# A change to a kernel

A Trainium2 kernel in raw Bass. Each change is traced through the code before it is run; then its result is given, and at the end why.

## The inputs

From the reference program:

~~~python
kernel_name = 'mk_vit_tower_d2_tok_img768_r4_d709d2'
~~~

The reference program's inputs, by name, type and shape:

~~~text
x: float32 [64, 3, 64, 64]
L0_tok_gamma: float32 [3840]
L0_tok_beta: float32 [3840]
L0_tok_W: float32 [3840, 192]
L0_tok_b: float32 [192]
L0_attn_qkv_w: float32 [576, 192]
L0_attn_qkv_b: float32 [576]
L0_attn_out_w: float32 [192, 192]
L0_attn_out_b: float32 [192]
L0_ffn_router_w: float32 [192, 8]
L0_ffn_router_b: float32 [8]
L0_ffn_w1: float32 [8, 192, 288]
L0_ffn_b1: float32 [8, 288]
L0_ffn_w2: float32 [8, 288, 192]
L0_ffn_b2: float32 [8, 192]
L1_attn_ln1_w: float32 [192]
L1_attn_ln1_b: float32 [192]
L1_attn_ln2_w: float32 [192]
L1_attn_ln2_b: float32 [192]
L1_attn_decay: float32 [192]
L1_attn_first: float32 [192]
L1_attn_Wk_a: float32 [192, 192]
L1_attn_Wv_a: float32 [192, 192]
L1_attn_Wr_a: float32 [192, 192]
L1_attn_Wo_a: float32 [192, 192]
L1_attn_Wk_f: float32 [768, 192]
L1_attn_Wv_f: float32 [192, 768]
L1_attn_Wr_f: float32 [192, 192]
L1_ffn_Wg: float32 [8, 192]
L1_ffn_bg: float32 [8]
L1_ffn_Wqkv: float32 [576, 192]
L1_ffn_bqkv: float32 [576]
L1_ffn_Wproj: float32 [192, 192]
L1_ffn_bproj: float32 [192]
L1_ffn_A: float32 [8, 16, 192]
L1_ffn_ba: float32 [8, 16]
L1_ffn_Bm: float32 [8, 576, 16]
L1_ffn_bb: float32 [8, 576]
~~~

## The kernel

This version passes the check below. Parts that the changes do not touch are left out, as marked.

~~~python
from contextlib import ExitStack
import numpy as np
import concourse.bass as bass
from concourse import mybir
F32 = mybir.dt.float32
F16 = mybir.dt.float16
ALU = mybir.AluOpType
ACT = mybir.ActivationFunctionType
AX = mybir.AxisListType.X
P = 128
C = 192
CB = C - P
SEQ = 16
NT = 8
TOK = NT * P
# ... lines 16 to 20 left out
E = 8
# ... lines 22 to 65 left out
class Fills:
    def __init__(self):
        self.bank, self.before, self.done, self.release = {}, {}, {}, {}
        self.latest, self.count, self.total = {}, {}, 0
    def add(self, name, bank=None, by=None, at=None, counted=True):
        if bank is None:
            bank = self.total % 8
        self.bank[name] = bank
        self.before[name] = self.latest.get(bank)
        self.latest[bank] = name
        by = by or f"bank_free{bank}"
        self.count[by] = at or self.count.get(by, 0) + 1
        self.release[name] = (by, self.count[by])
        if counted:
            self.total += 1
            self.done[name] = self.total
def plan_fills():
    f = Fills()
    def gated(hf):
        f.add(("ce", hf))
        f.add(("la", hf), by="hw_ready", at=2 * hf + 1)
    f.add("beta")
    for t in range(NT + 1):
        if t < NT:
            f.add(("tokT", t, 0))
            f.add(("tokT", t, 1), by="tokx_ready")
        if t:
            f.add(("tok", t - 1))
    def norm(phase, pairs=range(4)):
        for pr in pairs:
            if phase.startswith("mix"):
                f.add(("x", phase, pr), by="xf_ready")
# ... lines 98 to 106 stand in the diff
                for s in SLOTS:
                    f.add(("qkv", a, hf, s[0]), by="qkv_ready")
            elif step in ("values0", "values1"):
                for g in range(4):
                    f.add(("va", a, hf, int(step[-1]), g), by="v_dve_ready" if g % 2 == 0 else "v_act_ready")
                for g in range(2):
                    f.add(("vb", a, hf, int(step[-1]), g), by="v_act_ready")
            else:
                for pr in range(2):
                    f.add((step, a, hf, pr), by={"st": "st_ready", "pt": "pt_ready", "ot": "ot_ready"}.get(step))
    norm("attn0")
    attention(0)
    for u in range(UNITS + 1):
        if u < UNITS:
            for n, _, _ in unit_chunks(u):
                f.add(("h", n), bank=n % 4, by="gelu_ready")
            if u == 0:
                f.add(("x", "moe", 2), bank=4, by="x_ready", at=7)
                f.add(("x", "moe", 3), bank=5, by="x_ready", at=8)
# ... lines 126 to 135 left out
    norm("mix1", (0, 1))
    for n in "kvr":
        f.add((n, 0), by="kvr_ready")
    norm("mix1", (2, 3))
# ... lines 140 to 142 left out
    for pr in range(4):
        f.add(("wo", pr))
    norm("mix2", (0, 1))
    for m in range(6):
        f.add(("kf", 0, m), by="relu_ready")
    norm("mix2", (2, 3))
    for pr in range(2):
        f.add(("r", 0, pr), by="tanh_ready")
    for m in range(6):
        f.add(("kf", 1, m), by="relu_ready")
    for pr in range(2):
        f.add(("kv", 0, pr))
    for pr in range(2):
        f.add(("r", 1, pr), by="tanh_ready")
    for pr in range(2):
# ... lines 158 to 170 stand in the diff
def build(nc, tok_x, tok_w, tok_wh, tok_g, tok_bt, tok_b, early, moe1, moe2, moe_b2, late, full, cols, rows, consts,
          out):
    f = plan_fills()
    with ExitStack() as ctx:
        def sb(name, shape, dt=F32):
            return ctx.enter_context(nc.sbuf_tensor(name, shape, dt))
        def sem(name):
            return ctx.enter_context(nc.semaphore(name))
        H = sb("H", [P, NT, C])
        K = sb("K", [P, K_N])
        col = sb("col", [P, C_N])
# ... lines 182 to 191 left out
        mv = sb("mv", [P, NT, 2])
        ve = sb("ve", [P, NT])
        rstd = sb("rstd", [P, NT])
        xn = sb("xn", [P, NT // 2, 2 * P])
        X_hi = sb("X_hi", [P, NT, 2, P], F16)
        X_lo = sb("X_lo", [P, NT, P], F16)
        gat = sb("gat", [P, 6, NT, E])
        gsum = sb("gsum", [P, 4, NT])
# ... lines 200 to 208 left out
        RW = 3 * BW
        R = sb("R", [P, 14 * RW])
        Q = sb("Q", [P, 6144])
# ... lines 212 to 214 left out
        Z = T[:, 0:NT * C].rearrange("p (t n) -> p t n", t=NT)
        raw_w = T[:, 0:5760].rearrange("p (k s n) -> p k s n", k=6, s=5)
        raw_wh = T[:, 5760:6144].rearrange("p (k n) -> p k n", k=2)
        tok_in = [R[:, 8192 + 960 * i:8192 + 960 * (i + 1)] for i in range(3)]
        tx_n = [R[:, 1024 * i:1024 * i + 1024] for i in range(2)]
        tx_hi = [R[:, 2048 + 512 * i:2560 + 512 * i].bitcast(F16).rearrange("p (k n) -> p k n", k=8) for i in range(2)]
        tx_lo = [R[:, 3072 + 512 * i:3584 + 512 * i].bitcast(F16).rearrange("p (k n) -> p k n", k=8) for i in range(2)]
        wf = R[:, 4096:4096 + 1536].rearrange("p (k n) -> p k n", k=8)
        wt_hi = R[:, 5632:6400].bitcast(F16).rearrange("p (k n) -> p k n", k=8)
        wt_lo = R[:, 6400:7168].bitcast(F16).rearrange("p (k n) -> p k n", k=8)
        gbt = R[:, 7168:7168 + 64]
        raw_early = R[:, 12416:12416 + 2 * EARLY_N].rearrange("p (k n) -> p k n", k=2)
        KAbd = R[:, 0:4096].bitcast(F16).rearrange("p (l s n) -> p l s n", l=2, s=SH)
        KVBbd = R[:, 4096:6144].bitcast(F16).rearrange("p (l s n) -> p l s n", l=2, s=SH)
        VAbd = R[:, 6144:10240].bitcast(F16).rearrange("p (l s n) -> p l s n", l=2, s=SH)
        VA = R[:, 12288:16384].bitcast(F16).rearrange("p (l s n) -> p l s n", l=2, s=SH)
        VB = R[:, 10240:12288].bitcast(F16).rearrange("p (l s n) -> p l s n", l=2, s=SH)
# ... lines 232 to 235 left out
        m1a = R[:, 16384:16384 + M1].bitcast(F16).rearrange("p (l n) -> p l n", l=2)
        m1b = R[:, 16384 + M1:16384 + 2 * M1].bitcast(F16).rearrange("p (l n) -> p l n", l=2)
        m2 = sb("m2", [P, 2, NCH * C], F16)
        def qv(at, n):
            return Q[:, at:at + n].bitcast(F16)
        pairs = {"QA": qv(0, 512), "KA": qv(512, 512), "VA": qv(1024, 512), "KVB": qv(1536, 512), "QB": qv(2048, 512)}
        pairs = {k: v.rearrange("p (l n) -> p l n", l=2) for k, v in pairs.items()}
        ST = Q[:, 2560:3584].rearrange("p (r t k n) -> p r t k n", r=2, t=2, k=2)
        SM = Q[:, 3584:4352].rearrange("p (r h j) -> p r h j", r=2, j=SEQ)
        PT = Q[:, 4352:5376].bitcast(F16).rearrange("p (l t k n) -> p l t k n", l=2, t=4, k=2)
# ... lines 246 to 253 stand in the diff
        ctT = Q[0:E, 4608:5632]
        sy_ah = Q[:, 0:512].bitcast(F16)
        sy_al = Q[:, 512:1024].bitcast(F16)
        sy_bh = Q[:, 1024:1280].bitcast(F16)
        sy_bl = Q[:, 1280:1536].bitcast(F16)
        sy_hi = (sy_ah[:, 0:HALF], sy_bh, sy_ah[:, HALF:TOK])
        sy_lo = (sy_al[:, 0:HALF], sy_bl, sy_al[:, HALF:TOK])
        kfr = [Q[:, 1536 + 512 * i:2048 + 512 * i] for i in range(2)]
        kfs = [R[:, 512 * i:512 + 512 * i] for i in range(2)]
        kfh = Q[:, 3072:4608].bitcast(F16).rearrange("p (m n) -> p m n", m=6)
        kfl = Q[:, 4608:6144].bitcast(F16).rearrange("p (m n) -> p m n", m=6)
        kfh = (kfh, R[:, 8192:9728].bitcast(F16).rearrange("p (m n) -> p m n", m=6))
        kfl = (kfl, R[:, 9728:11264].bitcast(F16).rearrange("p (m n) -> p m n", m=6))
        tr_ = R[:, 2048:2048 + 4 * 2 * C].rearrange("p (r n) -> p r n", r=4)
        uu = R[:, 6144:6144 + 4 * C].rearrange("p (r n) -> p r n", r=2)
        xt_f = {n: v.rearrange("p (r t k n) -> p r t k n", r=4, t=2, k=2)
                for n, v in (("mix1", Q[:, 0:2048]), ("mix2", R[:, 4096:6144]))}
        EV = Q[:, 2048:2048 + 3 * HALF]
        crep1 = R[:, 19456:20480].rearrange("p (t n) -> p t n", t=NT)
        ceF = R[:, 16384:17408]
        hwF = R[:, 17408:17920]
        hw_hi = R[:, 17920:18432].bitcast(F16)
        hw_lo = R[:, 18432:18944].bitcast(F16)
        cstack = R[:, 18944:19456].bitcast(F16)
        r_ = [R[:, RW * i:RW * (i + 1)] for i in range(14)]
# ... lines 279 to 281 left out
        loaded = {n: sem("in_" + n) for n in ("consts", "cols", "tokw", "tokg", "early", "moe", "late", "full", "b2")}
        x_in = [sem(f"x_in{i}") for i in range(3)]
        out_done = sem("out_done")
        psum_filled = sem("psum_filled")
# ... lines 286 to 288 left out
        dve_step = sem("dve_step")
        act_step = sem("act_step")
# ... lines 291 to 335 left out
        h_ready = sem("h_ready")
# ... lines 337 to 360 left out
        NM, NL, N1 = len(moe_pieces), len(late_pieces), 2 * M1 // 576
        @block.sync
        def _(sp):
# ... lines 364 to 377 left out
            for t in range(3, NT):
# ... lines 379 to 382 left out
            sp.dma_start(T[:, 0:2 * M1], moe1).then_inc(loaded["moe"], 16)
            sp.wait_ge(wlo, N1)
            sp.dma_start(raw_m2, moe2).then_inc(loaded["moe"], 16)
            sp.wait_ge(wlo, NM)
            sp.dma_start(T[:, 0:2 * LATE_N], late).then_inc(loaded["late"], 16)
            sp.wait_ge(wlo, NM + 2 * len(late_cuts))
            sp.dma_start(raw_f, full).then_inc(loaded["full"], 16)
            for pr in range(4):
                sp.wait_ge(h_ready, pr + 1)
                sp.dma_start(out[:, 2 * pr:2 * pr + 2, :], H[:, 2 * pr:2 * pr + 2, :]).then_inc(out_done, 16)
            sp.wait_ge(out_done, 4 * 16)
        @block.gpsimd
        def _(pool):
# ... lines 396 to 409 left out
            for t in range(NT):
                one_over_std(n, t)
                n += 1
            for t in range(NT):
                one_over_std(n, t)
                n += 1
            for i, (raw, hi, lo, _) in enumerate(moe_pieces):
                low_part(i, raw, hi, lo)
            for t in range(NT):
                one_over_std(n, t)
                n += 1
            for i, (raw, hi, lo, _) in enumerate(late_pieces):
                low_part(NM + i, raw, hi, lo)
            pool.wait_ge(wlo, NM + NL)
            nc.gpsimd.tensor_copy(fullp[64:64 + E, 0, FW + 576:FULL_N],
                                  fullp[64:64 + E, 1, FW + 576:FULL_N]).then_inc(wlo, 1)
            pool.wait_ge(wlo, NM + NL + 1)
# ... lines 427 to 467 left out
            for phase in range(2):
                for t in range(NT):
# ... lines 470 to 472 left out
        def _(act):
# ... lines 474 to 484 left out
            for t in range(NT):
# ... lines 486 to 501 left out
            def x_high(phase, pairs_=range(4)):
                for pr in pairs_:
                    name = ("x", phase, pr)
                    filled(name)
                    nc.scalar.activation(X_hi[:, 2 * pr:2 * pr + 2],
                                         bank(name).rearrange("p (t k n) -> p t k n", t=2, k=2),
                                         ACT.Copy).then_inc(hi_ready, 1)
                    hn[0] += 1
            def x_high_affine(phase, pairs_):
                for pr in pairs_:
                    act.wait_ge(xf_ready, xf[0] + 1)
                    xf[0] += 1
                    nc.scalar.activation(X_hi[:, 2 * pr:2 * pr + 2], xt_f[phase][:, pr], ACT.Copy).then_inc(hi_ready, 1)
# ... lines 515 to 521 stand in the diff
                        name = ("va", a, hf, hl, g)
                        filled(name)
                        nc.scalar.activation(VA[:, hl, 8 * g:8 * g + 8, :],
                                             bank(name).bitcast(F16).rearrange("p (s n) -> p s n", s=8),
                                             ACT.Copy).then_inc(v_act_ready, 1)
                    for g in range(2):
                        name = ("vb", a, hf, hl, g)
                        filled(name)
# ... lines 530 to 536 stand in the diff
                        n0 = 2 * a + hf
                        if n0:
                            act.wait_ge(bd_ready, 3 * n0)
                        for i, (s, o, m) in enumerate(SLOTS):
                            name = ("qkv", a, hf, s)
                            filled(name)
                            nc.scalar.activation(pairs[s][0:m, 0, :], bank(name)[0:m], ACT.Identity,
                                                 bias=col16[0:m, cb + i:cb + i + 1]).then_inc(hi_ready, 1)
                            hn[0] += 1
                    elif step == "st":
                        for pr in range(2):
                            name = ("st", a, hf, pr)
# ... lines 549 to 553 left out
                    elif step in ("values0", "values1"):
                        values(hf, int(step[-1]))
                    elif step == "s":
                        for pr in range(2):
                            act.wait_ge(smax_ready, 2 * (2 * a + hf) + pr + 1)
                            nc.scalar.activation(SM[:, pr], SM[:, pr], ACT.Exp).then_inc(exp_ready, 1)
                    elif step in ("pt", "ot"):
                        for pr in range(2):
                            name = (step, a, hf, pr)
                            filled(name)
                            v = bank(name).rearrange("p (t k n) -> p t k n", t=2, k=2)
                            d = PT[:, 0] if step == "pt" else O_hi
                            nc.scalar.activation(d[:, 2 * pr:2 * pr + 2, 0], v[:, :, 0], ACT.Copy).then_inc(act_step, 1)
                            ast[0] += 1
# ... lines 568 to 587 stand in the diff
            lp = [0]
            def late_high():
                if lp[0] < NL:
                    if lp[0] == 0:
                        act.wait_ge(loaded["late"], 16)
                    if lp[0] == 2 * len(late_cuts):
                        act.wait_ge(loaded["full"], 16)
                    high_part(*late_pieces[lp[0]])
                    lp[0] += 1
            for u in range(UNITS):
                for n, c, slot in unit_chunks(u):
# ... lines 599 to 618 left out
            while lp[0] < NL:
# ... lines 620 to 679 left out
            def gate_exp(hf):
                act.wait_ge(gmax_ready, 2 + hf)
                ts = slice(4 * hf, 4 * hf + 4)
                nc.scalar.activation(gat[:, 1, ts], gat[:, 1, ts], ACT.Exp).then_inc(exp_ready, 1)
            def gated(hf):
                sl = slice(HALF * hf, HALF * (hf + 1))
                name = ("ce", hf)
                filled(name)
                nc.scalar.activation(ceF[:, sl], bank(name), ACT.Copy).then_inc(ce_ready, 1)
                nc.scalar.activation(cstack[0:E, sl], bank(name)[0:E], ACT.Copy).then_inc(act_step, 1)
                nc.scalar.activation(cstack[64:64 + E, sl], bank(name)[0:E], ACT.Copy).then_inc(hi_ready, 1)
                ast[0] += 1
                act.wait_ge(hw_ready, 2 * hf + 1)
                nc.scalar.activation(hw_hi[:, sl], hwF, ACT.Copy).then_inc(hi_ready, 1)
# ... lines 694 to 703 stand in the diff
            chain = [0]
            hn = [0]
            nn = [0]
            ev = [0]
            def link(ins):
                ins.then_inc(dve_step, 1)
                chain[0] += 1
                dve.wait_ge(dve_step, chain[0])
            def filled(name):
                dve.wait_ge(psum_filled, f.done[name])
            def released(name):
# ... lines 715 to 722 left out
            def tok_stats(t):
                dve.wait_ge(x_in[t % 3], 16 * (t // 3 + 1))
                a = 0
                for i, (n, _) in enumerate(GROUPS):
# ... lines 727 to 753 left out
            def tok_out(t):
                name = ("tok", t)
                filled(name)
                V.scalar_tensor_tensor(H[:, t], bank(name)[:, 0:C], 1.0 / WS, tokb[:], ALU.mult,
# ... lines 758 to 794 left out
            nn[0] = NT
# ... lines 796 to 809 left out
            def x_fill(k):
                return f.done[("x", PHASES[k // NT], k % NT // 2)]
            xc = [0]
            def norm_tiles(src, ready=None, tiles=range(NT)):
                last = None
                for t in range(tiles[0], tiles[-1] + 2):
                    if t in tiles:
                        if ready:
                            ready(t)
                        now = ln_stats(t, src)
                    if last:
                        ln_norm(t - 1, src, last, xc[0])
                        xc[0] += 1
                    last = now
            def norm_twice(hf, k):
# ... lines 825 to 827 left out
                if 1 <= k < 5:
                    t = 4 * hf + k - 1
                    dve.wait_ge(rstd_ready, first[k - 1])
                    link(V.tensor_scalar(Z[:, t], H[:, t], mv[:, t, 0:1], rstd[:, t:t + 1], ALU.subtract, ALU.mult))
                    second[k - 1] = ln_stats(t, Z)
                if k < 4:
                    first[k] = ln_stats(4 * hf + k, H)
            first, second = {}, {}
            def x_low(phase, pairs_=range(4)):
                for pr in pairs_:
                    name = ("x", phase, pr)
                    next_high()
                    b = bank(name).rearrange("p (t k n) -> p t k n", t=2, k=2)
                    V.tensor_tensor(X_lo[:, 2 * pr:2 * pr + 2], b[:, :, 0], X_hi[:, 2 * pr:2 * pr + 2, 0], ALU.subtract)
                    V.tensor_tensor(X_hi[64:P, 2 * pr:2 * pr + 2, 1], b[64:P, :, 1], X_hi[64:P, 2 * pr:2 * pr + 2, 1],
                                    ALU.subtract).then_inc(x_ready, 1)
# ... lines 844 to 850 left out
                    V.tensor_scalar(xt_f[phase][:, pr, :, 0], b[:, :, 0], col[:, wa:wa + 1], col[:, ba:ba + 1],
                                    ALU.mult, ALU.add).then_inc(dve_step, 1)
                    chain[0] += 1
                    V.tensor_scalar(xt_f[phase][:, pr, :, 1], b[:, :, 1], col[:, wb:wb + 1], col[:, bb:bb + 1],
                                    ALU.mult, ALU.add).then_inc(xf_ready, 1)
            def x_affine_low(phase, pairs_):
                for pr in pairs_:
                    next_high()
                    x = xt_f[phase]
                    V.tensor_tensor(X_lo[:, 2 * pr:2 * pr + 2], x[:, pr, :, 0], X_hi[:, 2 * pr:2 * pr + 2, 0],
# ... lines 861 to 867 stand in the diff
                    name = ("qkv", a, hf, s)
                    next_high()
                    V.scalar_tensor_tensor(pairs[s][0:m, 1, :], bank(name)[0:m], col16[0:m, cb + i:cb + i + 1],
                                           pairs[s][0:m, 0, :], ALU.add, ALU.subtract).then_inc(qkv_ready, 1)
                def spread(hf, i):
                    dst, src, nh, mask = ((KAbd, "KA", HA, K_HM), (VAbd, "VA", HA, K_HM), (KVBbd, "KVB", HB, K_HMB))[i - 1]
                    dve.wait_ge(qkv_ready, 5 * (2 * a + hf) + i + 1)
                    for l in range(2):
                        v = dst[:, l].rearrange("p s (h j) -> p s h j", h=nh)
                        w = pairs[src][:, l].rearrange("p (s j) -> p s j", j=SEQ)
                        for h in range(nh):
                            ins = V.tensor_scalar(v[:, :, h], w, K[:, mask + h:mask + h + 1], None, ALU.mult)
                    ins.then_inc(bd_ready, 1)
# ... lines 881 to 908 left out
                def low_rows(hf, step):
                    for pr in range(2):
                        name = (step, a, hf, pr)
                        next_high()
                        v = bank(name).rearrange("p (t k n) -> p t k n", t=2, k=2)
                        sl = slice(2 * pr, 2 * pr + 2)
                        if step == "pt":
                            V.tensor_tensor(PT[:, 1, sl, 0], v[:, :, 0], PT[:, 0, sl, 0], ALU.subtract)
                            V.tensor_tensor(PT[0:CB, 1, sl, 1], v[0:CB, :, 1], PT[0:CB, 0, sl, 1],
                                            ALU.subtract).then_inc(pt_ready, 1)
                        else:
                            V.tensor_tensor(O_lo[:, sl], v[:, :, 0], O_hi[:, sl, 0], ALU.subtract)
                            V.tensor_tensor(O_hi[64:P, sl, 1], v[0:CB, :, 1], O_hi[0:CB, sl, 1],
                                            ALU.subtract).then_inc(ot_ready, 1)
                def project(hf):
                    for pr in range(2):
                        name = ("pj", a, hf, pr)
                        filled(name)
                        t = 4 * hf + 2 * pr
                        V.scalar_tensor_tensor(H[:, t:t + 2],
                                               bank(name)[:, 0:2 * C].rearrange("p (t n) -> p t n", t=2),
                                               1.0 / (WS * WS), H[:, t:t + 2], ALU.mult,
                                               ALU.add).then_inc(bank_free[f.bank[name]], 1)
                        released(name)
                        after_pair(2 * hf + pr)
                def probabilities(hf):
                    values(hf, 0)
                    softmax_in(hf, 0)
                    softmax_in(hf, 1)
# ... lines 938 to 968 stand in the diff
                filled(name)
                lg = bank(name)[:, 0:nt * E].rearrange("p (t e) -> p t e", t=nt)
                g = gat[:, :, tiles]
                V.tensor_scalar(g[:, 0], lg, 1.0 / WS, None, ALU.mult).then_inc(bank_free[f.bank[name]], 1)
                released(name)
                small = [P, nt, E]
                link(V.tensor_reduce(gsum[:, 0, tiles], g[:, 0], AX, ALU.max))
                V.tensor_tensor(g[:, 1], g[:, 0], gsum[:, 0, tiles][:, :, None].broadcast_to(small),
                                ALU.subtract).then_inc(gmax_ready, 1)
                dve.wait_ge(exp_ready, en[0] + 1)
                en[0] += 1
                link(V.tensor_reduce(gsum[:, 1, tiles], g[:, 1], AX, ALU.add))
                link(V.reciprocal(gsum[:, 2, tiles], gsum[:, 1, tiles]))
                link(V.tensor_tensor(g[:, 2], g[:, 1], gsum[:, 2, tiles][:, :, None].broadcast_to(small), ALU.mult))
                full4 = [P, nt, E, E]
# ... lines 984 to 990 stand in the diff
                link(V.tensor_tensor(equal, equal, greater, ALU.add))
                link(V.tensor_reduce(g[:, 3], equal, AX, ALU.add))
                link(V.scalar_tensor_tensor(g[:, 4], g[:, 3], 1.5, g[:, 2], ALU.is_lt, ALU.mult))
                if twice:
                    link(V.tensor_scalar(g[:, 5], g[:, 4], 2.0, None, ALU.mult))
            norm_now = []
            tok_stats(2)
            for t in range(NT):
                if t + 2 < NT:
                    tok_norm(t + 2)
                if t + 3 < NT:
                    tok_stats(t + 3)
                if t + 1 < NT:
                    tok_low(t + 1)
# ... lines 1005 to 1012 stand in the diff
            link(V.tensor_scalar(b2s[:], b2s[:], WS, None, ALU.mult))
            gates("router0", slice(0, NT), False)
            V.tensor_scalar(gat[:, 5], gat[:, 4], 1.0 / WS, None, ALU.mult).then_inc(gate_ready, 1)
            dve.wait_ge(gate_ready, 1)
            for u in range(UNITS + 1):
                if u < UNITS:
                    for n, _, slot in unit_chunks(u):
                        dve.wait_ge(gelu_ready, n + 1)
                        V.tensor_tensor(hgl[slot], ge[n % 3], hgh[slot], ALU.subtract).then_inc(hp_ready, 1)
                if u:
                    hf, e = divmod(u - 1, E)
                    for pr in range(2):
# ... lines 1025 to 1028 left out
                        for j in range(2):
                            t = 4 * hf + 2 * pr + j
                            ins = V.scalar_tensor_tensor(H[:, t], bank(name)[:, C * j:C * j + C], gat[:, 5, t, e:e + 1],
                                                         H[:, t], ALU.mult, ALU.add)
                        ins.then_inc(bank_free[f.bank[name]], 1)
                    if e == E - 1:
                        for pr in range(2):
# ... lines 1036 to 1039 left out
                            V.scalar_tensor_tensor(H[:, t:t + 2],
                                                   bank(name)[:, 0:2 * C].rearrange("p (t n) -> p t n", t=2), 1.0 / WS,
                                                   H[:, t:t + 2], ALU.mult, ALU.add).then_inc(bank_free[f.bank[name]], 1)
# ... lines 1043 to 1123 left out
            norm_tiles(Z, wo_out, range(0, 4))
            x_affine("mix2", (0, 1))
            norm_tiles(Z, wo_out, range(4, 8))
# ... lines 1127 to 1139 left out
            def ffn_out(hf):
                for pr in range(2):
# ... lines 1142 to 1150 left out
                    link(V.tensor_tensor(H[:, t:t + 2], H[:, t:t + 2], Z[:, t:t + 2], ALU.add))
# ... lines 1152 to 1154 left out
            norm_tiles(H, tiles=range(0, 4))
            ffn_out(1)
            link(V.memset(cstack[0:96, :], 0.0))
            def gates_by_rank(hf):
                tiles = slice(4 * hf, 4 * hf + 4)
                gates(("router1", hf), tiles, True)
                V.tensor_copy(crep1[:, tiles].rearrange("p t (r e) -> p t r e", e=E),
                              gat[:, 5, tiles][:, :, None, :].broadcast_to([P, 4, 16, E])).then_inc(gate_ready, 1)
            def gated(hf):
                sl = slice(HALF * hf, HALF * (hf + 1))
                name = ("ce", hf)
                next_high()
                V.tensor_tensor(cstack[32:32 + E, sl], bank(name)[0:E], cstack[0:E, sl],
                                ALU.subtract).then_inc(bank_free[f.bank[name]], 1)
                name = ("la", hf)
                filled(name)
                dve.wait_ge(ce_ready, hf + 1)
                if hf:
                    dve.wait_ge(hw_ready, 2)
                V.scalar_tensor_tensor(hwF, bank(name), col16[:, C_BA:C_BA + 1], ceF[:, sl], ALU.add,
                                       ALU.mult).then_inc(hw_ready, 1)
                next_high()
# ... lines 1177 to 1187 stand in the diff
            def free(name):
                if f.before[name]:
                    by, count = f.release[f.before[name]]
                    pe.wait_ge(readers[by], count)
            def mm(o, w, x, start, stop):
                return T_.matmul(o, w, x, start=start, stop=stop, skip_group_check=True)
            ident = K[:, K_ID:K_ID + P]
            pe.wait_ge(loaded["consts"], 16)
            pe.wait_ge(loaded["tokg"], 32)
            pe.wait_ge(loaded["tokw"], 16 * 7)
            def beta():
# ... lines 1199 to 1231 left out
            for t in range(NT + 1):
                if t < NT:
# ... lines 1234 to 1237 left out
            def turn(phase, pairs_=range(4)):
                for pr in pairs_:
                    name = ("x", phase, pr)
                    free(name)
                    for j in range(2):
                        xc[0] += 1
                        pe.wait_ge(xn_ready, xc[0])
                        t = 2 * pr + j
                        for k in range(2):
                            last = T_.transpose(bank(name)[:, 256 * j + P * k:256 * j + P * k + P],
                                                xn[:, t % 4, P * k:P * k + P], ident)
                    last.then_inc(psum_filled, 1)
# ... lines 1250 to 1269 left out
            def attention(a, x_pairs, before):
                wa, wb = (early_a, early_b) if a == 0 else (late_a, late_b)
                def qkv(hf):
# ... lines 1273 to 1275 left out
                    for i, (s, o, m) in enumerate(SLOTS):
                        name = ("qkv", a, hf, s)
# ... lines 1278 to 1285 left out
                def scores(hf):
# ... lines 1287 to 1290 left out
                    for pr in range(2):
                        name = ("st", a, hf, pr)
# ... lines 1293 to 1332 left out
                def turn_probabilities(hf):
                    for pr in range(2):
                        name = ("pt", a, hf, pr)
# ... lines 1336 to 1343 left out
                def outputs(hf):
# ... lines 1345 to 1347 left out
                    for pr in range(2):
                        name = ("ot", a, hf, pr)
# ... lines 1350 to 1362 left out
                            last = mm(o, VB[0:CB, 1, g], PT[0:CB, 0, t, 1, q], False, True)
                        last.then_inc(psum_filled, 1)
                def project(hf):
                    c1 = EARLY["out0"] if a == 0 else LATE["proj"]
                    for pr in range(2):
                        name = ("pj", a, hf, pr)
                        free(name)
                        pe.wait_ge(ot_ready, 2 * (2 * a + hf) + pr + 1)
                        for j in range(2):
                            t = 2 * pr + j
# ... lines 1373 to 1379 stand in the diff
                        qkv(hf)
                    elif step == "st":
                        scores(hf)
                    elif step in ("values0", "values1"):
                        values(hf, int(step[-1]))
                    elif step == "s":
                        turn_scores(hf)
                    elif step == "pt":
                        turn_probabilities(hf)
                    elif step == "ot":
                        outputs(hf)
                    else:
                        project(hf)
            def router(name, tiles, wa, wb, at, bias):
                free(name)
                for i, t in enumerate(tiles):
# ... lines 1396 to 1398 left out
            turn("attn0")
            pe.wait_ge(wearly, 4)
            pe.wait_ge(cols_ready, 10)
            attention(0, 2, {("pj", 1): lambda: turn("moe", (0, 1))})
            pe.wait_ge(x_ready, 6)
            pe.wait_ge(wlo, NM)
            for u in range(UNITS + 1):
                if u < UNITS:
                    for n, c, _ in unit_chunks(u):
                        free(("h", n))
                        by_rows(bank(("h", n)), m1a, m1b, P * c, P, u // E).then_inc(psum_filled, 1)
                if u == 0:
                    turn("moe", (2, 3))
                    pe.wait_ge(x_ready, 8)
                    router("router0", range(NT), early_a, early_b, EARLY["router"], R_RT)
# ... lines 1414 to 1447 left out
            pe.wait_ge(wlo, NM + NL + 1)
# ... lines 1449 to 1459 left out
            turn("mix1", (0, 1))
            pe.wait_ge(x_ready, 10)
            kvr(0)
            turn("mix1", (2, 3))
# ... lines 1464 to 1513 left out
            turn("mix2", (0, 1))
            pe.wait_ge(x_ready, 14)
            ffn_keys(0)
            turn("mix2", (2, 3))
# ... lines 1518 to 1521 left out
            receptance(1)
            ffn_values(1)
            def gated(hf):
                name = ("ce", hf)
                free(name)
                pe.wait_ge(gate_ready, 2 + hf)
                for i in range(4):
                    last = T_.transpose(bank(name)[:, P * i:P * i + P], crep1[:, 4 * hf + i], ident)
                last.then_inc(psum_filled, 1)
                name = ("la", hf)
# ... lines 1532 to 1543 stand in the diff
        for j in range(-1, 17):
            a, b = i in (-1, 16), j in (-1, 16)
            if a and b:
                continue
            where = halo if a or b else (corner, edge, inner)[2 - (i in (0, 15)) - (j in (0, 15))]
            where += [(i, j, c) for c in range(3)]
    return inner + edge + corner + halo
def _weight_rows(order):
    rows = np.full((FEAT, 5), PDIM)
    for n, (i, j, c) in enumerate(order):
        for s, (di, dj) in enumerate(((0, 0), (0, 1), (0, -1), (1, 0), (-1, 0))):
# ... lines 1555 to 1558 left out
def _constants():
# ... lines 1560 to 1566 left out
    k[:, K_BNW:K_BNW + 30] = [x for _, w in GROUPS for x in (w, 1, w) * 2]
    k[:, K_TRI:K_TRI + E * E] = (np.arange(E)[None, :] < np.arange(E)[:, None]).reshape(-1)
    return k
def kernel(**inputs):
# ... lines 1571 to 1579 left out
    tok_x = tok.reshape(NT, P, FEAT)
# ... lines 1581 to 1586 left out
    def spread(v):
        z = np.concatenate([v, np.zeros(1, f32)])
        a = z[rows[:PIX]].reshape(6, P, 5).transpose(1, 0, 2).reshape(P, 30)
        b = z[live].reshape(2, P).T.copy()
        return a, b
    ga, gb = spread(g["L0_tok_gamma"])
    gb[64:, 1] = gb[:64, 1]
    ba, bb = spread(g["L0_tok_beta"])
# ... lines 1595 to 1638 left out
    args.append(nc.dram_tensor("out", (P, NT, C), F32, kind="ExternalOutput").ap())
# ... lines 1640 to 1642 left out
~~~

## The check

Each version is built for the chip and then run in the instruction-level simulator with its race detector on. The run must end, and the outputs must be finite and agree with the reference within bounds. A version can fail by a data race, a semaphore race, a deadlock, NaN or inf, wrong values, a read of memory that it has not written, or a refusal by the build. The simulator fills memory that was never written with NaN and refuses most reads of bytes that still belong to an earlier tile.

## Change 1, to the kernel above

~~~diff
--- before.py
+++ after.py
@@ -98,9 +98,13 @@
             else:
                 f.add(("x", phase, pr), by="x_ready", at=4 * PHASES.index(phase) + pr + 1)
     def attention(a):
-        for step, hf in ATTENTION_ORDER:
+        for step, hf in ATTENTION_ORDER[a]:
             if a == 1 and (step, hf) == ("qkv", 1):
                 gated(1)
+            if a == 1 and (step, hf) == ("st", 0):
+                norm("attn1", (2, 3))
+            if a == 1 and (step, hf) == ("ot", 0):
+                f.add(("router1", 1))
             if a == 0 and (step, hf) == ("pj", 1):
                 norm("moe", (0, 1))
             if step == "qkv":
@@ -158,13 +162,14 @@
         f.add(("kv", 1, pr))
     norm("attn1", (0, 1))
     f.add(("router1", 0))
-    norm("attn1", (2, 3))
-    f.add(("router1", 1))
     gated(0)
     attention(1)
     return f
-ATTENTION_ORDER = (("qkv", 0), ("st", 0), ("values0", 0), ("s", 0), ("values1", 0), ("qkv", 1), ("pt", 0), ("ot", 0),
-                   ("st", 1), ("pj", 0), ("values0", 1), ("s", 1), ("values1", 1), ("pt", 1), ("ot", 1), ("pj", 1))
+ATTENTION_ORDER = (
+    (("qkv", 0), ("st", 0), ("values0", 0), ("s", 0), ("values1", 0), ("qkv", 1), ("pt", 0), ("ot", 0),
+     ("st", 1), ("pj", 0), ("values0", 1), ("s", 1), ("values1", 1), ("pt", 1), ("ot", 1), ("pj", 1)),
+    (("qkv", 0), ("st", 0), ("values0", 0), ("s", 0), ("values1", 0), ("pt", 0), ("ot", 0), ("qkv", 1),
+     ("pj", 0), ("st", 1), ("values0", 1), ("s", 1), ("values1", 1), ("pt", 1), ("ot", 1), ("pj", 1)))
 RECURRENCE_ORDER = (("maxima", 0), ("maxima", 1), ("states", 0), ("maxima", 2), ("states", 1), ("sums", 0),
                     ("states", 2), ("sums", 1), ("outputs", 0), ("sums", 2), ("outputs", 1), ("outputs", 2))
 PHASES = ("attn0", "moe", "mix1", "mix2", "attn1")
@@ -246,8 +251,7 @@
         O_hi = Q[:, 5376:5888].bitcast(F16).rearrange("p (t k n) -> p t k n", t=4, k=2)
         O_lo = Q[:, 5888:6144].bitcast(F16).rearrange("p (t n) -> p t n", t=4)
         smx = sb("smx", [P, 2, 3, 2 * NH])
-        rk = Q[:, 5120:5632].rearrange("p (t e f) -> p t e f", t=NT, e=E)
-        rk2 = Q[:, 5632:6144].rearrange("p (t e f) -> p t e f", t=NT, e=E)
+        ranks = [v.rearrange("p (l t e f) -> p l t e f", l=2, t=NT, e=E) for v in (Q[:, 5120:6144], R[:, 20480:21504])]
         ge = [Q[:, 512 * i:512 * i + 512] for i in range(3)]
         hgh = [Q[:, 1536 + 512 * i:1792 + 512 * i].bitcast(F16) for i in range(6)]
         hgl = [Q[:, 1792 + 512 * i:2048 + 512 * i].bitcast(F16) for i in range(6)]
@@ -515,7 +519,7 @@
                     hn[0] += 1
             xf = [0]
             ev = [0]
-            def attention(a, before, spare=lambda: None):
+            def attention(a, before, spare=lambda step: None):
                 cb = C_QB0 if a == 0 else C_QB1
                 def values(hf, hl):
                     for g in (1, 3):
@@ -530,7 +534,7 @@
                         nc.scalar.activation(VB[0:CB, hl, 16 * g:16 * g + 16, :],
                                              bank(name)[0:CB].bitcast(F16).rearrange("p (s n) -> p s n", s=16),
                                              ACT.Copy).then_inc(v_act_ready, 1)
-                for step, hf in ATTENTION_ORDER:
+                for step, hf in ATTENTION_ORDER[a]:
                     if (step, hf) in before:
                         before[step, hf]()
                     if step == "qkv":
@@ -568,20 +572,19 @@
                             nc.scalar.activation(d[0:CB, 2 * pr:2 * pr + 2, 1], v[0:CB, :, 1],
                                                  ACT.Copy).then_inc(hi_ready, 1)
                             hn[0] += 1
-                    if step != "pj":
-                        spare()
+                    spare((step, hf))
             x_high("attn0")
             mp = [0]
-            def moe_high():
-                for _ in range(2):
+            spare_pieces = {("qkv", 0): 3, ("qkv", 1): 3, ("ot", 0): 2, ("st", 1): 1, ("values1", 1): 2, ("pt", 1): 2,
+                            ("ot", 1): 1}
+            def moe_high(step):
+                for _ in range(spare_pieces.get(step, 0)):
                     if mp[0] < NM:
                         if mp[0] in (0, N1):
                             act.wait_ge(loaded["moe"], 16 if mp[0] == 0 else 32)
                         high_part(*moe_pieces[mp[0]])
                         mp[0] += 1
             attention(0, {("pj", 1): lambda: x_high("moe", (0, 1))}, moe_high)
-            while mp[0] < NM:
-                moe_high()
             x_high("moe", (2, 3))
             act.wait_ge(gmax_ready, 1)
             nc.scalar.activation(gat[:, 1], gat[:, 1], ACT.Exp).then_inc(exp_ready, 1)
@@ -694,10 +697,9 @@
                 hn[0] += 2
             x_high("attn1", (0, 1))
             gate_exp(0)
-            x_high("attn1", (2, 3))
             gated(0)
-            gate_exp(1)
-            attention(1, {("qkv", 1): lambda: gated(1)})
+            attention(1, {("st", 0): lambda: x_high("attn1", (2, 3)), ("ot", 0): lambda: gate_exp(1),
+                          ("qkv", 1): lambda: gated(1)})
         @block.vector
         def _(dve):
             V = nc.vector
@@ -861,7 +863,7 @@
                                     ALU.subtract)
                     V.tensor_tensor(X_hi[64:P, 2 * pr:2 * pr + 2, 1], x[64:P, pr, :, 1],
                                     X_hi[64:P, 2 * pr:2 * pr + 2, 1], ALU.subtract).then_inc(x_ready, 1)
-            def attention(a, after_pair, before_second=lambda: None, before_output=(), before_pj=lambda: None):
+            def attention(a, after_pair):
                 cb = C_QB0 if a == 0 else C_QB1
                 def low(hf, i):
                     s, o, m = SLOTS[i]
@@ -938,31 +940,46 @@
                     values(hf, 1)
                     softmax_out(0)
                     softmax_out(1)
-                low(0, 0)
-                low(0, 1)
-                spread(0, 1)
-                low(0, 2)
-                low(0, 3)
-                spread(0, 3)
-                low(0, 4)
-                spread(0, 2)
-                probabilities(0)
-                before_second()
-                for i in range(5):
-                    low(1, i)
-                low_rows(0, "pt")
-                spread(1, 1)
-                spread(1, 3)
-                low_rows(0, "ot")
-                spread(1, 2)
-                project(0)
-                probabilities(1)
-                low_rows(1, "pt")
-                for work in before_output:
-                    work()
-                low_rows(1, "ot")
-                before_pj()
-                project(1)
+                def operands(hf, between=lambda: None):
+                    low(hf, 0)
+                    low(hf, 1)
+                    spread(hf, 1)
+                    low(hf, 2)
+                    low(hf, 3)
+                    spread(hf, 3)
+                    low(hf, 4)
+                    between()
+                    spread(hf, 2)
+                if a == 0:
+                    operands(0)
+                    probabilities(0)
+                    for i in range(5):
+                        low(1, i)
+                    low_rows(0, "pt")
+                    spread(1, 1)
+                    spread(1, 3)
+                    low_rows(0, "ot")
+                    spread(1, 2)
+                    project(0)
+                    probabilities(1)
+                    low_rows(1, "pt")
+                    norm_tiles(H, tiles=range(0, 4))
+                    low_rows(1, "ot")
+                    x_low("moe", (0, 1))
+                    project(1)
+                else:
+                    operands(0, lambda: norm_tiles(H, tiles=range(4, 8)))
+                    x_low("attn1", (2, 3))
+                    probabilities(0)
+                    low_rows(0, "pt")
+                    gates_by_rank(1)
+                    low_rows(0, "ot")
+                    gated(1)
+                    operands(1, lambda: project(0))
+                    probabilities(1)
+                    low_rows(1, "pt")
+                    low_rows(1, "ot")
+                    project(1)
             en = [0]
             def gates(name, tiles, twice):
                 nt = tiles.stop - tiles.start
@@ -984,7 +1001,7 @@
                 of = g[:, 2][:, :, None, :].broadcast_to(full4)
                 oe = g[:, 2][:, :, :, None].broadcast_to(full4)
                 tri = K[:, K_TRI:K_TRI + E * E].rearrange("p (e f) -> p e f", e=E)[:, None].broadcast_to(full4)
-                equal, greater = rk[:, tiles], rk2[:, tiles]
+                equal, greater = ranks[twice][:, 0, tiles], ranks[twice][:, 1, tiles]
                 V.tensor_tensor(greater, of, oe, ALU.is_gt)
                 link(V.tensor_tensor(equal, of, oe, ALU.is_equal))
                 link(V.tensor_tensor(equal, equal, tri, ALU.mult))
@@ -1005,8 +1022,7 @@
                 tok_out(t)
             norm_tiles(H)
             x_low("attn0")
-            attention(0, lambda pr: None, before_output=[lambda: norm_tiles(H, tiles=range(0, 4))],
-                      before_pj=lambda: x_low("moe", (0, 1)))
+            attention(0, lambda pr: None)
             norm_tiles(H, tiles=range(4, 8))
             x_low("moe", (2, 3))
             dve.wait_ge(loaded["b2"], 16)
@@ -1177,11 +1193,8 @@
                 V.tensor_tensor(hw_lo[:, sl], hwF, hw_hi[:, sl], ALU.subtract).then_inc(hw_ready, 1)
             x_low("attn1", (0, 1))
             gates_by_rank(0)
-            norm_tiles(H, tiles=range(4, 8))
-            x_low("attn1", (2, 3))
             gated(0)
-            gates_by_rank(1)
-            attention(1, lambda pr: dve.sem_inc(h_ready, 1), before_second=lambda: gated(1))
+            attention(1, lambda pr: dve.sem_inc(h_ready, 1))
         @block.tensor
         def _(pe):
             T_ = nc.tensor
@@ -1373,7 +1386,7 @@
                             last = by_tokens(bank(name)[:, C * j:C * j + C], O_hi[:, t, 0], O_lo[:, t], O_hi[:, t, 1],
                                              wa, wb, slice(c1, c1 + C), R_OUT if a == 0 else R_PJ)
                         last.then_inc(psum_filled, 1)
-                for step, hf in ATTENTION_ORDER:
+                for step, hf in ATTENTION_ORDER[a]:
                     if (step, hf) in before:
                         before[step, hf]()
                     if step == "qkv":
@@ -1532,12 +1545,14 @@
                 free(name)
                 by_rows(bank(name), late_a, late_b, LATE["la"], P, hf).then_inc(psum_filled, 1)
                 pe.wait_ge(hw_ready, 2 * hf + 2)
-            for hf in range(2):
-                turn("attn1", (2 * hf, 2 * hf + 1))
+            def gate_router(hf):
                 pe.wait_ge(x_ready, 18 + 2 * hf)
                 router(("router1", hf), range(4 * hf, 4 * hf + 4), late_a, late_b, LATE["gate"], R_GT)
+            turn("attn1", (0, 1))
+            gate_router(0)
             gated(0)
-            attention(1, None, {("qkv", 1): lambda: gated(1)})
+            attention(1, None, {("st", 0): lambda: turn("attn1", (2, 3)), ("ot", 0): lambda: gate_router(1),
+                                ("qkv", 1): lambda: gated(1)})
 def _patch_order():
     inner, edge, corner, halo = [], [], [], []
     for i in range(-1, 17):
~~~

### Trace

1. Hunks in order.
- `plan_fills`: order indexed by `a`; `("x","attn1",2/3)` goes before `("st",0)`, `("router1",1)` before `("ot",0)`.
- `ATTENTION_ORDER`: a=0 keeps its list; a=1 runs pt, ot of half 0, then qkv 1, pj 0, st 1.
- `ranks`: Q[5120:6144] and R[20480:21504].
- ACT: `spare` takes the step; `spare_pieces` replaces two pieces per step; the drain loop goes; `x_high` and `gate_exp(1)` move.
- DVE: `operands`, two written orders, `norm_tiles(4..8)`, `x_low`, `gates_by_rank(1)`, `gated(1)` and `project(0)` move.
- PE: `gate_router`, with turn, router and gated as `before` hooks.

2. Does PE fill in plan order? Plan, numbered locally: x0=0, x1=1, router0=2, ce0=3, la0=4, qkv0=5..9, x2=10, x3=11, st=12,13, values0=14..19, s=20,21, values1=22..27, pt=28,29, router1=30, ot=31,32, ce1=33, la1=34, qkv1=35..39, pj0=40,41, st1=42,43, values0 of half 1=44..49. PE runs `turn("attn1",(0,1))`, `gate_router(0)`, `gated(0)`, then the same list with hooks at `("st",0)`, `("ot",0)`, `("qkv",1)`. The plan tests the same three steps. `psum_filled` numbers agree.

3. Can a bank wait form a cycle? Each fill waits for the one eight earlier.
- x2 waits router0 and x3 waits ce0, both released by DVE before `attention(1)`.
- st 12 waits la0 (`hw_ready` 1), st 13 waits a qkv release. Values 14..17 wait qkv; 18,19 wait x2,x3, that is `x_ready` 19 and 20. DVE runs `x_low("attn1",(2,3))` before `probabilities(0)`, and ACT runs `x_high` before its st step.
- s waits st; values1 waits values0; pt waits s. Router 30 waits va 22, evicted by DVE in `values(0, 1)`.
- ot waits 23,24; ce1, la1 wait 25,26; qkv1 waits 27 (vb), 28,29 (pt), 30 (router), 31 (ot). DVE releases each before `operands(1)`.
- pj0 waits ot 32 and ce1 33. st1 waits la1 34 (`hw_ready` 3) and qkv 35. Values 48,49 wait pj 40,41; `project(0)` sits inside `operands(1)`, before `probabilities(1)`. No cycle.

4. Does each `next_high` meet its own `hi_ready`? ACT in attention 1: qkv0 gives 5, x_high 2, pt 2, ot 2, gated(1) 2, qkv1 5, pt 2, ot 2. DVE: low 5, x_low 2, low_rows pt 2, ot 2, gated(1) 2, low 5, then pt and ot. The sequences coincide; `gates_by_rank(1)` and `gate_exp(1)` add no high count.

5. Is x tile production reachable? PE's turn before st waits on `xn_ready` of tiles 4..7. DVE makes these after `low(0,4)`, which needs only the qkv fills already issued. `xn[:, t % 4]` is reused after pairs 0 and 1 have been transposed, the fills `x_fill` names. H tiles 4..7 are first altered by `project(1)`, so the later normalisation sees the same values. The one_over_std tile order is unchanged.

6. Exponentials: `exp_ready` now sees gate 0, two softmax, gate 1, two softmax. DVE's gates wait `en[0] + 1`. The softmax lines are left out. Could `en` count only gates? Then router0 in the passing code would wait for 1 after four attention exps had already run, and the following reduction of `g[:, 1]` would not be ordered behind ACT's Exp. That code passes the race detector, so softmax must advance `en` too. DVE's sequence is gates(0), softmax 0, gates(1), softmax 1, matching ACT. `gmax_ready` for gate 1 is 3: ACT waits `2 + hf` = 3 before ot, and DVE raises it from router 30, which precedes ot on PE. ACT blocked there has already finished pt, all that DVE needed.

7. Gate semaphores: PE's `gated(1)` waits `gate_ready` 3, raised by `gates_by_rank(1)` before `low_rows(0,"ot")`. The la fill uses X of half 1; `gate_router(1)` already waited `x_ready` 18+2 = 20. qkv(1) comes after this. For qkv(0) the inputs are guarded by 18 and by `pe.wait_ge(hw_ready, 2)`.

8. Memory of the moved work. Old ranks at Q[5120:6144] would now hit PT (4352:5376) and O_hi/O_lo (5376:6144), live in half 0. `ranks[True]` moves to R[20480:21504]. Does it fit? R is 14·3·BW wide; BW is left out. `r_` and the R views do not settle it; 512 would give exactly 21504. The printed R views of this phase end at crep1, 20480; KAbd, VAbd, VA and VB end at 16384. Earlier users (m1b, the recurrence) lie before mix2, and DVE is behind PE fills made since. The view 2·8·8·8 = 1024 matches both slices. Each rank element is written by the two comparisons, with `link` before the reads.

9. Overwrites by half 1. KAbd, VAbd and KVBbd are rewritten after qkv1 fills, which PE issues after st, values and ot of half 0; the Trainium skill's TensorE page says matmuls complete in program order. ACT rewrites `pairs` only after `bd_ready` 3·3 = 9, and `spread(0,2)` has delivered the ninth. VA, VB and PT are rewritten after the ot0 fills. O_hi is rewritten behind ot1 fills, after pj0. cstack and ceF use separate halves. hwF is rewritten after `hw_ready` 2, which DVE raised only after ACT's first hw_hi.

10. Attention 0's `spare_pieces` sum: 3+3+2+1+2+2+1 = 14. Is NM at most 14? M1's definition is left out; `N1 = 2 * M1 // 576` and R's end allow M1 = 2304, NCH = 18: 8 pieces plus 18·192/576 = 6, giving 14. That agrees with the table exactly, though it is an inference. A larger NM would leave Pool waiting for high parts that ACT never makes.

11. Pool needs all NM low parts before its third one_over_std loop, which serves the moe norm. DVE calls `norm_tiles(H, range(0,4))` after `low_rows(1,"pt")`. Does piece 14, issued by ACT after `("ot",1)`, depend on that norm? ACT's ot1 copies need PE's ot1 fills, which need `pt_ready` from the preceding low_rows and banks of values1 (eight back), already evicted. So ACT reaches piece 14 while DVE waits, Pool proceeds and the norm completes. The hook `x_high("moe", (0, 1))` comes after `spare(("ot",1))`, so it cannot block it. Cumulative counts 3, 6, 8, 9: index 8 is taken at st1 and waits `loaded["moe"]` 32, whose DMA waits only for eight low parts already fed.

12. Output: `project(0)` raises `h_ready` 1,2 and `project(1)` 3,4, in the order SP waits. The closures `gates_by_rank`, `gated`, `norm_tiles` and `x_low` are bound before the calls that use them.

13. Weighing: orders, counts and banks agree across plan, PE, ACT and DVE. The riskiest new arrangement is piece 14 after `("ot",1)`, closed by `low_rows(1, "pt")` standing before the norm. The riskiest access is R[20480:21504]; its fit and the table sum rest on omitted constants. A pass is the forecast, with a hang or bounds error as remaining risk.

Verdict before the run: it passes the check (chance of passing: 83 in 100).

### Result

The version passed the check.

## Why change 1 passed

A near version failed with a data race:

~~~text
RaceCondition: Single-core race (core 0)
WRITE(Q) without proper synchronization with prior op READ(Q) which is DVE instruction #861, but this WRITE is only synchronized with DVE instructions through #853.
Prior Instruction I-2669 : DVE TensorReduce wait:S[dve_step]>=269 out=[dt.float32@gat_set+224:[[384, 128], [1, 32]]] in=[dt.float32@Q_set+5376:[[6144, 128], [8, 32], [1, 8]]] op=AluOpType.add axis=AxisListType.X  update:S[dve_step]++1
[cut]
~~~

From that version to this one:

~~~diff
--- before.py
+++ after.py
@@ -252,6 +252,5 @@
         O_lo = Q[:, 5888:6144].bitcast(F16).rearrange("p (t n) -> p t n", t=4)
         smx = sb("smx", [P, 2, 3, 2 * NH])
-        rk = Q[:, 5120:5632].rearrange("p (t e f) -> p t e f", t=NT, e=E)
-        rk2 = Q[:, 5632:6144].rearrange("p (t e f) -> p t e f", t=NT, e=E)
+        ranks = [v.rearrange("p (l t e f) -> p l t e f", l=2, t=NT, e=E) for v in (Q[:, 5120:6144], R[:, 20480:21504])]
         ge = [Q[:, 512 * i:512 * i + 512] for i in range(3)]
         hgh = [Q[:, 1536 + 512 * i:1792 + 512 * i].bitcast(F16) for i in range(6)]
@@ -1003,5 +1002,5 @@
                 oe = g[:, 2][:, :, :, None].broadcast_to(full4)
                 tri = K[:, K_TRI:K_TRI + E * E].rearrange("p (e f) -> p e f", e=E)[:, None].broadcast_to(full4)
-                equal, greater = rk[:, tiles], rk2[:, tiles]
+                equal, greater = ranks[twice][:, 0, tiles], ranks[twice][:, 1, tiles]
                 V.tensor_tensor(greater, of, oe, ALU.is_gt)
                 link(V.tensor_tensor(equal, of, oe, ALU.is_equal))
~~~

The easiest place to break is the scratch of the moved `gates_by_rank(1)`, which now runs between `low_rows(0, "pt")` and `low_rows(0, "ot")`. With the old `rk`/`rk2`, tiles 4 to 7 occupy Q[5376:5632] and Q[5888:6144], which lie in `O_hi` (5376:5888) and `O_lo` (5888:6144). ACT's ot copy into `O_hi` waits for the ot fills and, through `gate_exp(1)`, for `gmax_ready` 3. Neither waits for the gate's later reduce.

The near version's message shows this. The prior read starts at Q+5376 and spans 32 rows of 8. Its output at gat+224 is 3·64 + 4·8, so it is `link(V.tensor_reduce(g[:, 3], equal, AX, ALU.add))` for tiles 4 to 7. #853 fits the subtraction that raises `gmax_ready`, since the reduce is the eighth V call after it. The writer is not printed; it is likely ACT's `O_hi` copy.

`ranks[twice]` puts router1's scratch in R[20480:21504], outside every attention view of Q, while router0 keeps Q. Before the change, `gates_by_rank(1)` stood ahead of `attention(1)`, so DVE's later increments ordered it before `O_hi`. The rule, from the message, is that another engine's write must be synchronised with the earlier read of the same bytes. The run also supports the agreement of plan, PE, ACT and DVE orders.

On a chip. No chip run of this version is shown, and a pass in the simulator leaves that open.

The trace in hindsight. The forecast was right. Step 8 decided it: it saw that the old ranks would meet `O_hi`/`O_lo` in half 0 and that R takes their place. It is false in one part, "would now hit PT (4352:5376)": the moved gate uses tiles 4 to 7 only, Q[5376:5632] and Q[5888:6144], which start at and beyond the end of PT. It also did not name the missing order, `gmax_ready` against the final reduce.

Step 3 is also false where it says "DVE releases each before `operands(1)`": by the plan, fills 23 and 25 (odd `va` groups) and 26 and 27 (`vb`) are released by ACT through `v_act_ready`. ACT's `values1` step comes before its pt and ot steps, so no cycle follows. The sum of 14 pieces and the fill distances recount correctly. The fit of R (42·BW), NM = 14 with M1 = 2304, and the softmax's use of `en` rested on left-out lines. The pass settles that R[20480:21504] is in bounds and that the piece table leaves no engine waiting; it does not print the constants.

To carry over. When work is moved into a phase whose views alias its scratch, compare the exact slice it uses with the buffers live there, and check that the next writer waits for the scratch's last read, not for an earlier increment of the same routine.
